# Group-norm inverse square root moved from VectorE to GpSimd in both stages, using a power operation and one refinement step

A Trainium2 kernel in raw Bass, reviewed for correctness before it was run.

## The reference

~~~python
import numpy as np
import jax
import jax.numpy as jnp
def _softmax(x, axis=-1):
    return jax.nn.softmax(x, axis=axis)
def _gelu(x):
    return jax.nn.gelu(x, approximate=True)
def _silu(x):
    return jax.nn.silu(x)
def _sigmoid(x):
    return jax.nn.sigmoid(x)
def _layernorm(x, axis=-1, eps=1e-5):
    m = jnp.mean(x, axis=axis, keepdims=True)
    v = jnp.var(x, axis=axis, keepdims=True)
    return (x - m) / jnp.sqrt(v + eps)
def _scatter_add(tgt, idx, src, axis=0):
    return tgt.at[idx].add(src)
def _segment_sum(src, seg, n):
    return jax.ops.segment_sum(src, seg, n)
kernel_name = 'mk_conv_preact_d2_conv_nchw512_f38dea'
def setup_inputs(seed: int = 0):
    np.random.seed(seed)
    _w = jnp.asarray
    def _rec_inputs():
        import jax
        import jax.numpy as jnp
        _gk = jax.random.key(seed)
        x = -0.0002928 + 1 * jax.random.normal(jax.random.fold_in(_gk, 1), (8, 512, 32, 32), jnp.float32)
        return x
    x = _rec_inputs()
    def _L0_conv_setup():
        import jax, jax.numpy as jnp
        import numpy as np
        NUM_HEADS = 8
        key = jax.random.key(seed)
        ks = jax.random.split(key, 7)
        C = 512
        x = jax.random.normal(ks[0], (8, C, 32, 32), dtype=jnp.float32)
        s = 1.0 / np.sqrt(C)
        Wq = jax.random.normal(ks[1], (C, C), dtype=jnp.float32) * s
        bq = jax.random.normal(ks[2], (C,), dtype=jnp.float32) * 0.02
        Wk = jax.random.normal(ks[3], (C, C), dtype=jnp.float32) * s
        bk = jax.random.normal(ks[4], (C,), dtype=jnp.float32) * 0.02
        Wv = jax.random.normal(ks[5], (C, C), dtype=jnp.float32) * s
        bv = jax.random.normal(ks[6], (C,), dtype=jnp.float32) * 0.02
        return {'x': x, 'Wq': Wq, 'bq': bq, 'Wk': Wk, 'bk': bk, 'Wv': Wv, 'bv': bv}
    _L0_conv_all = _L0_conv_setup()
    _L0_conv_in = {k: v for k, v in _L0_conv_all.items() if k in ('Wq', 'bq', 'Wk', 'bk', 'Wv', 'bv', )}
    del _L0_conv_all
    def _L1_conv_setup():
        import jax, jax.numpy as jnp
        import numpy as np
        from jax import lax
        def _get_mu(x):
            bs, depth, h, w = x.shape
            ix = jnp.arange(1, h + 1, dtype=x.dtype).reshape(1, 1, h, 1)
            iy = jnp.arange(1, w + 1, dtype=x.dtype).reshape(1, 1, 1, w)
            sumX = jnp.maximum(x.sum((2, 3)), 1e-09)
            mu_x = jnp.maximum(jnp.round((ix * x).sum((2, 3)) / sumX), 1.0)
            mu_y = jnp.maximum(jnp.round((iy * x).sum((2, 3)) / sumX), 1.0)
            lin = jnp.linspace(-1.0, 1.0, h, dtype=x.dtype)
            mu_xg = lin[(mu_x - 1.0).astype(jnp.int32)]
            mu_yg = lin[(mu_y - 1.0).astype(jnp.int32)]
            return (mu_xg, mu_yg)
        def _get_mask(x, mask_weight, filt):
            bs, depth, h, w = x.shape
            mu_x, mu_y = _get_mu(x)
            posX = jnp.linspace(-1.0, 1.0, h, dtype=x.dtype).reshape(1, 1, h, 1)
            posY = jnp.linspace(-1.0, 1.0, w, dtype=x.dtype).reshape(1, 1, 1, w)
            m = jnp.abs(posX - mu_x[:, :, None, None]) + jnp.abs(posY - mu_y[:, :, None, None])
            m = 1.0 - m * mask_weight.reshape(1, depth, 1, 1)
            m = jnp.maximum(m, -1.0)
            m = jnp.where(filt.reshape(1, depth, 1, 1) == 1.0, m, 1.0)
            return m
        key = jax.random.key(seed)
        k1, k2, k3, k4 = jax.random.split(key, 4)
        bs, depth, h, w = (32, 512, 28, 28)
        out_c, kh, kw = (512, 3, 3)
        x = jax.random.uniform(k1, (bs, depth, h, w), dtype=jnp.float32)
        weight = jax.random.normal(k2, (out_c, depth, kh, kw), dtype=jnp.float32) * 0.02
        bias = jax.random.normal(k3, (out_c,), dtype=jnp.float32) * 0.02
        mask_weight = jax.random.uniform(k4, (depth,), dtype=jnp.float32)
        filt = jnp.ones((depth, 1), dtype=jnp.float32)
        return {'x': x, 'weight': weight, 'bias': bias, 'mask_weight': mask_weight, 'filter': filt, 'padding': 1}
    _L1_conv_all = _L1_conv_setup()
    _L1_conv_in = {k: v for k, v in _L1_conv_all.items() if k in ('weight', 'bias', 'mask_weight', 'filter', )}
    del _L1_conv_all
    return {
        "x": x,
        "L0_conv_Wq": _L0_conv_in["Wq"],
        "L0_conv_bq": _L0_conv_in["bq"],
        "L0_conv_Wk": _L0_conv_in["Wk"],
        "L0_conv_bk": _L0_conv_in["bk"],
        "L0_conv_Wv": _L0_conv_in["Wv"],
        "L0_conv_bv": _L0_conv_in["bv"],
        "L1_conv_weight": _L1_conv_in["weight"],
        "L1_conv_bias": _L1_conv_in["bias"],
        "L1_conv_mask_weight": _L1_conv_in["mask_weight"],
        "L1_conv_filter": _L1_conv_in["filter"],
    }
def reference(x, L0_conv_Wq, L0_conv_bq, L0_conv_Wk, L0_conv_bk, L0_conv_Wv, L0_conv_bv, L1_conv_weight, L1_conv_bias, L1_conv_mask_weight, L1_conv_filter):
    import jax
    import jax.numpy as jnp
    def _L0_conv_ref(x, Wq, bq, Wk, bk, Wv, bv):
        import jax, jax.numpy as jnp
        import numpy as np
        NUM_HEADS = 8
        B, C, W, H = x.shape
        hd = C // NUM_HEADS
        S = W * H
        t = x.reshape(B, C, S).transpose(0, 2, 1)
        q = t @ Wq.T + bq
        k = t @ Wk.T + bk
        v = t @ Wv.T + bv
        q = q.reshape(B * NUM_HEADS, S, hd)
        k = k.reshape(B * NUM_HEADS, S, hd)
        v = v.reshape(B * NUM_HEADS, S, hd)
        scores = jnp.einsum('gqd,gkd->gqk', q, k) / jnp.sqrt(jnp.asarray(hd, x.dtype))
        attn = jax.nn.softmax(scores, axis=-1)
        wv = jnp.einsum('gqk,gkd->gqd', attn, v)
        wv = wv.reshape(B, S, NUM_HEADS, hd).transpose(0, 2, 3, 1)
        return wv.reshape(B, C, W, H)
    def _L1_conv_ref(x, weight, bias, mask_weight, filter, padding):
        import jax, jax.numpy as jnp
        import numpy as np
        from jax import lax
        def _get_mu(x):
            bs, depth, h, w = x.shape
            ix = jnp.arange(1, h + 1, dtype=x.dtype).reshape(1, 1, h, 1)
            iy = jnp.arange(1, w + 1, dtype=x.dtype).reshape(1, 1, 1, w)
            sumX = jnp.maximum(x.sum((2, 3)), 1e-09)
            mu_x = jnp.maximum(jnp.round((ix * x).sum((2, 3)) / sumX), 1.0)
            mu_y = jnp.maximum(jnp.round((iy * x).sum((2, 3)) / sumX), 1.0)
            lin = jnp.linspace(-1.0, 1.0, h, dtype=x.dtype)
            mu_xg = lin[(mu_x - 1.0).astype(jnp.int32)]
            mu_yg = lin[(mu_y - 1.0).astype(jnp.int32)]
            return (mu_xg, mu_yg)
        def _get_mask(x, mask_weight, filt):
            bs, depth, h, w = x.shape
            mu_x, mu_y = _get_mu(x)
            posX = jnp.linspace(-1.0, 1.0, h, dtype=x.dtype).reshape(1, 1, h, 1)
            posY = jnp.linspace(-1.0, 1.0, w, dtype=x.dtype).reshape(1, 1, 1, w)
            m = jnp.abs(posX - mu_x[:, :, None, None]) + jnp.abs(posY - mu_y[:, :, None, None])
            m = 1.0 - m * mask_weight.reshape(1, depth, 1, 1)
            m = jnp.maximum(m, -1.0)
            m = jnp.where(filt.reshape(1, depth, 1, 1) == 1.0, m, 1.0)
            return m
        mask = _get_mask(x, mask_weight, filter)
        x_relu = jnp.maximum(x * mask, 0.0)
        out = lax.conv_general_dilated(x_relu, weight, window_strides=(1, 1), padding=[(padding, padding), (padding, padding)], dimension_numbers=('NCHW', 'OIHW', 'NCHW'))
        return out + bias.reshape(1, -1, 1, 1)
    def _gn(v, G=32, eps=1e-5):
        B_, C_, H_, W_ = v.shape
        g = v.reshape(B_, G, C_ // G, H_, W_)
        m = jnp.mean(g, axis=(2, 3, 4), keepdims=True)
        s = jnp.var(g, axis=(2, 3, 4), keepdims=True)
        return ((g - m) / jnp.sqrt(s + eps)).reshape(v.shape)
    def _ln_c(v, eps=1e-6):
        m = jnp.mean(v, axis=1, keepdims=True)
        s = jnp.var(v, axis=1, keepdims=True)
        return (v - m) / jnp.sqrt(s + eps)
    def _ln_t(v, eps=1e-5):
        m = jnp.mean(v, axis=-1, keepdims=True)
        s = jnp.var(v, axis=-1, keepdims=True)
        return (v - m) / jnp.sqrt(s + eps)
    def _to_tokens(v):
        B_, C_, H_, W_ = v.shape
        return v.reshape(B_, C_, H_ * W_).transpose(0, 2, 1)
    def _from_tokens(t, like):
        B_, C_, H_, W_ = like.shape
        return t.transpose(0, 2, 1).reshape(B_, C_, H_, W_)
    x = x + _L0_conv_ref(_gn(x), L0_conv_Wq, L0_conv_bq, L0_conv_Wk, L0_conv_bk, L0_conv_Wv, L0_conv_bv)
    x = x + _L1_conv_ref(_gn(x), L1_conv_weight, L1_conv_bias, L1_conv_mask_weight, L1_conv_filter, 1)
    return x
_drawn_inputs = setup_inputs
def setup_inputs(seed=0):
    import zlib
    import numpy as np
    out = dict(_drawn_inputs(seed))
    spreads = {'L1_conv_filter': (1.0, 0.2)}
    factors = {'L0_conv_bq': 50.886, 'L0_conv_bk': 38.867, 'L0_conv_bv': 8.0, 'L1_conv_bias': 3.924}
    for name, (base, spread) in spreads.items():
        noise = np.random.default_rng([zlib.crc32(name.encode()), seed]).standard_normal(out[name].shape)
        drawn = base * np.exp(spread * noise) if base else spread * noise
        out[name] = jnp.asarray(drawn.astype(out[name].dtype))
    for name, factor in factors.items():
        out[name] = (out[name] * factor).astype(out[name].dtype)
    return out
~~~

## The kernel before

This version passed the check below.

Parts that the change does not touch are left out, as marked.

~~~python
from contextlib import ExitStack
import concourse.bass as bass
from concourse import mybir
F32 = mybir.dt.float32
F16 = mybir.dt.float16
I32 = mybir.dt.int32
ALU = mybir.AluOpType
ACT = mybir.ActivationFunctionType
AX = mybir.AxisListType
P = 128
B, C, HW = 8, 512, 32
S = HW * HW
NC = C // P
HALF = 512
TOK = 128
D = 64
SEG = C // D
HPI = S // TOK
HPH = HALF // TOK
GRP = 16
WSCALE = 256.0
EPS = 1e-5
ROUND = 12582912.0
MAGIC = float(0x5F3759DF)
UNITS = SEG
MAX_QUOTA = [2, 3, 3, 3, 3, 2, 0, 0]
C_ID, C_GRP, C_ONE, C_ROWI, C_ROWP, C_COLI, C_COLP, C_END = 0, 128, 256, 320, 354, 388, 424, 460
UC = 192
UNIT_SLOTS = (1, 2, 4, 5)
UQ = B * len(UNIT_SLOTS)
PAIRS = B // 2
K8 = 2 * NC
PW = HW + 2
TJ = HW // 4
BLK = PW * (TJ + 1)
RK = 4 * BLK
NPOS = 6
U_AT = (0, 2, 3, 4, 5, 1)
VN = K8 * PW * TJ
B_Q, B_K, B_CONV, B_MASKW, B_FILT = 0, 4, 8, 12, 16
class Count:
    def __init__(self, per):
        self.n, self.per, self.i, self.entry = 0, per, None, 0
    def loop(self, i):
        self.i, self.entry = i, self.n
    def done(self, passes):
        assert self.n - self.entry == self.per, (self.n - self.entry, self.per)
        self.i, self.n = None, self.entry + self.per * passes
    def value(self):
        return self.n if self.i is None else self.i * self.per + self.n
def bank_turn(n, period, banks=3):
    left = (0, 4, 2)[period % banks]
    def bank_of(k):
        k %= period
        return k % banks if k < period - left else (k - period) % 2
    return bank_of(n), next(d for d in range(1, period) if bank_of(n - d) == bank_of(n))
def ring_items(u, nxt, prev, v_units, stat):
    first = sum(MAX_QUOTA[:u])
    tiles = [("max", first + k) for k in range(MAX_QUOTA[u])] if nxt else []
    at = {"a": tiles[0:1], "b": tiles[1:2], "c": tiles[2:]}
    at["d"] = [("value", u // 2)] if v_units and u % 2 else []
    if nxt and u == UNITS - 2:
        at["d"].append(("shift", 0))
    if u in stat:
        at["d"].append(("stat", stat.index(u)))
    if prev and u == 2:
        at["d"].append(("den", 0))
    if prev == "direct":
        at["d"] = [x for x in at["d"] if x[0] != "den"]
    return at
def stat_units(s, more):
    if more:
        return (4, 6) if s == 1 else ()
    return (3, 5) if s == 3 else ()
def den_direct(s, more):
    return not more and s >= HPH
FIRST_ORDER = (0, 2, 1, 3)
def build(nc, x, wqT, wkT, wvT, chan, bv, wcu, const, out):
    x_img = x.rearrange("b (c p) s -> b p c s", p=P)
    out_img = out.rearrange("b (c p) s -> b p c s", p=P)
    x1 = nc.dram_tensor("x1_scratch", (B, C, S), F32, kind="Internal").ap()
    u_dram = nc.dram_tensor("u_scratch", (P, NPOS * 2, UQ * UC), F16, kind="Internal").ap()
    u_unit = u_dram.rearrange("p a (q n) -> q p a n", n=UC)
    x1_pair = x1.rearrange("(g i) (c p) s -> g c p i s", p=P, i=2)
    out_pair = out.rearrange("(g i) (c p) s -> g c p i s", p=P, i=2)
    recip_row = nc.dram_tensor("recip_scratch", (2, 512), F32, kind="Internal").ap()
    x1_img = x1.rearrange("b (c p) s -> b p c s", p=P)
    top = ExitStack()
    with top:
        def sem(name):
            return top.enter_context(nc.semaphore(name))
        def sb(stack, name, shape, dt):
            return stack.enter_context(nc.sbuf_tensor(name, shape, dt))
        cst = sb(top, "cst", [P, C_END], F32)
        prm = sb(top, "prm", [P, 20], F32)
        bn = sb(top, "bn", [P, K8, 2, 6], F32)
        mv = sb(top, "mv", [P, K8, 2], F32)
        gmv = sb(top, "gmv", [P, K8, 2], F32)
        dm = sb(top, "dm", [P, K8], F32)
        ve = sb(top, "ve", [P, K8], F32)
        nt = sb(top, "nt", [P, 2, K8], F32)
        rstd = sb(top, "rstd", [P, K8], F32)
        nbias = sb(top, "nbias", [P, K8], F32)
        mxy = sb(top, "mxy", [P, 4, K8], F32)
        mwf = sb(top, "mwf", [P, NC], F32)
        ident = cst[:, C_ID:C_ID + P]
        grp = cst[:, C_GRP:C_GRP + P]
        ones = cst[:, C_ONE:C_ONE + D]
        bank = [top.enter_context(nc.psum_tensor(f"bank{k}", [P, 512], F32)) for k in range(8)]
        sc_bank = bank[0:3]
        v_ring = bank[3:6]
        pv_bank = bank[6]
        qk_bank = bank[7]
        s_const = sem("const_loaded")
        s_stat = sem("stat_step")
        s_passed = sem("passed")
        s1 = {n: sem(n) for n in (
            "w_loaded0", "w_loaded1", "w_hi_done", "w_split", "x_loaded", "x_first0", "x_first1", "x_first2",
            "x_first3", "xr_loaded0", "xr_loaded1", "kb_clear", "xn_ready", "xn_hi", "xn_split",
            "qk_ready", "qk_out", "qk_full", "qk_split", "qk_moved", "ring_full", "ring_free",
            "min_done", "shift_sent", "shift_row", "scores_full", "exp_done", "pv_done", "sum0", "sum1",
            "u_in", "u_act", "u_pool",
            "u_out0", "u_out1", "u_out2", "den_full", "pv_out", "den_out", "den_in", "recip_done", "recip_out", "recip_in", "o_done", "resid_done", "x1_stored", "value_out")}
        def statistics(dve, signal, step, cols):
            def chain(ins):
                ins.then_inc(signal, 1)
                step.n += 1
            def sync():
                dve.wait_ge(signal, step.value())
            def moments(k, half, src):
                chain(dve.bn_stats(bn[:, k, half], src))
            def aggregate():
                sync()
                dve.sem_inc(s_passed, 1)
                for k in range(cols):
                    chain(dve.bn_aggr(mv[:, k], bn[:, k]))
            def centre(src, release):
                chain(dve.tensor_copy(gmv[:, 0:cols].rearrange("p c k -> p (c k)"), src[:, 0:2 * cols]))
                sync()
                dve.sem_inc(release, 1)
                chain(dve.tensor_tensor(dm[:, 0:cols], mv[:, 0:cols, 0], gmv[:, 0:cols, 0], ALU.subtract))
                sync()
                chain(dve.tensor_tensor(dm[:, 0:cols], dm[:, 0:cols], dm[:, 0:cols], ALU.mult))
            def finish(src, release):
                v, t0, t1, rs = ve[:, 0:cols], nt[:, 0, 0:cols], nt[:, 1, 0:cols], rstd[:, 0:cols]
                chain(dve.scalar_tensor_tensor(out=v, in0=src[:, 0:cols], scalar=EPS, in1=gmv[:, 0:cols, 1],
                                               op0=ALU.add, op1=ALU.add))
                sync()
                dve.sem_inc(release, 1)
                chain(dve.tensor_scalar(t0.bitcast(I32), v.bitcast(I32), 1, None, ALU.logical_shift_right))
                sync()
                chain(dve.tensor_scalar(rs.bitcast(I32), t0.bitcast(I32), -1.0, MAGIC, ALU.mult, ALU.add))
                for _ in range(4):
                    sync()
                    chain(dve.tensor_tensor(t0, rs, rs, ALU.mult))
                    sync()
                    chain(dve.scalar_tensor_tensor(out=t1, in0=t0, scalar=-0.5, in1=v,
                                                   op0=ALU.mult, op1=ALU.mult))
                    sync()
                    chain(dve.scalar_tensor_tensor(out=rs, in0=t1, scalar=1.5, in1=rs,
                                                   op0=ALU.add, op1=ALU.mult))
                sync()
                chain(dve.scalar_tensor_tensor(out=nbias[:, 0:cols], in0=gmv[:, 0:cols, 0], scalar=-1.0, in1=rs,
                                               op0=ALU.mult, op1=ALU.mult))
            return moments, aggregate, centre, finish
        def stat_steps(cols):
            return 2 * cols, 3 * cols, 3 * cols + 3, 3 * cols + 3 + 3 + 12 + 1
        _, STAT_AGG, STAT_DEV, STAT_STEPS = stat_steps(NC)
        S2_MOM, S2_AGG, S2_DEV, S2_STEPS = stat_steps(K8)
        def statistics_sum(pe, dst, k, cols):
            if k == 0:
                return pe.matmul(dst[:, 0:2 * cols], grp, mv[:, 0:cols].rearrange("p c k -> p (c k)"),
                                 start=True, stop=True)
            return pe.matmul(dst[:, 0:cols], grp, dm[:, 0:cols], start=True, stop=True)
        st1 = ExitStack()
        xs = sb(st1, "xs", [P, NC, HALF], F32)
        w_hi = sb(st1, "w_hi", [P, 3, NC, C], F16)
        w_lo = sb(st1, "w_lo", [P, 3, NC, C], F16)
        xn32 = sb(st1, "xn32", [P, HALF], F32)
        xn_hi = sb(st1, "xn_hi", [P, 2, NC, HALF], F16)
        xn_lo = sb(st1, "xn_lo", [P, 2, NC, HALF], F16)
        bv_row = sb(st1, "bv_row", [P, C], F32)
        qk_hi = sb(st1, "qk_hi", [P, 2, NC, HALF], F16)
        qk_lo = sb(st1, "qk_lo", [P, 2, NC, HALF], F16)
        qk32 = sb(st1, "qk32", [P, 2, HALF], F32)
        val, xr, k_a, q_a, k_b, q_b = ([] for _ in range(6))
        for half in range(2):
            if half == 1:
                u_g = sb(st1, "u_g", [P, 3, UC], F32)
                u_t = sb(st1, "u_t", [P, 2, UC], F32)
                u_w = [sb(st1, f"u_w{n}", [P, 2, 2, UC], F16) for n in range(3)]
            own = [(val, "val", [P, HPH, C], F32), (xr, "xr", [P, NC, HALF], F32)] + [
                (v, name, [P, SEG, HALF], F16) for v, name in ((k_a, "k_a"), (q_a, "q_a"), (k_b, "k_b"), (q_b, "q_b"))]
            for v, name, shape, dt in own if half == 0 else own[2:] + own[:2]:
                v.append(sb(st1, f"{name}{half}", shape, dt))
        prob = sb(st1, "prob", [P, 8, 512], F32)
        psum_acc = sb(st1, "prob_sum", [P, 2, 2, 512], F32)
        nmax = sb(st1, "nmax", [P, SEG, 2], F32)
        nmin = sb(st1, "nmin", [P, SEG], F32)
        shift = sb(st1, "shift", [SEG, 2, TOK], F16)
        pv_sb = sb(st1, "pv_sb", [P, 512], F32)
        den_sb = sb(st1, "den_sb", [P, 512], F32)
        den_col = sb(st1, "den_col", [P, 8], F32)
        recip_col = sb(st1, "recip_col", [P, 8], F32)
        q_av, q_bv = ([v[half][:].rearrange("p (j e) t -> p e j t", e=2) for half in range(2)] for v in (q_a, q_b))
        stage = prob[:].rearrange("p (a k) n -> p a k n", a=2)
        PER_RING = HPI * (16 + 1 + 1) + 2 * HPH + 2
        def tokens(s):
            return s // HPH, slice((s % HPH) * TOK, (s % HPH + 1) * TOK)
        st1.close()
        st2 = top.enter_context(ExitStack())
        tile2 = [sb(st2, f"tile2_{n}", [P, 2, S], F32) for n in range(2)]
        r_mem = sb(st2, "r_mem", [P, K8 * RK + TJ + 1], F32)
        tab_mem = sb(st2, "tab_mem", [P, 4, K8, 4 * (TJ + 1)], F32)
        t_a = sb(st2, "t_a", [P, VN], F32)
# ... lines 216 to 227 left out
        NV, NU = len(v_ring2), len(u_slab)
# ... lines 229 to 232 left out
        QR = K8 * PW
        d_of = [r_left[:, 3 * QR - 1:4 * QR - 1, 0:TJ]] + [r_row[:, q * QR:(q + 1) * QR, 0:TJ] for q in range(4)] \
            + [r_row[:, 0:QR, 1:TJ + 1]]
        rows, cols, wrow, wcol = (tab_mem[:, k] for k in range(4))
        rows, wrow = rows[:, :, 0:PW], wrow[:, :, 0:PW]
        mask_v = [v[:, 0:RK].rearrange("p (q n) -> p q n", q=4) for v in (t_a, t_b)]
        def v_view(v):
            return v.rearrange("p (k h w) -> p k h w", k=K8, h=PW)
        def v_rows(v):
            return v.rearrange("p (r w) -> p r w", w=TJ)
        s2 = {n: sem(n) for n in (
            "u_loaded0", "u_loaded1", "u_loaded2", "u_loaded3", "u_used", "tile_in0", "tile_in1", "stat2_step",
            "sum2_full", "sum2_free", "pad_clear", "mask_step", "tables", "r_normed", "mask_out", "mask_used",
            "relu_done", "v_step", "v_made", "v_cast", "v_split", "conv_full", "free0", "free1", "y_step",
            "final_done", "res_in0", "res_in1", "y_stored0", "y_stored1", "tile_stored0", "tile_stored1")}
        def bank_at(pos, co):
            return bank[4 * (pos % 2) + co]
        def free_sem(pos):
            return s2[f"free{pos % 2}"]
        def freed(pair, pos, co):
            return 12 * pair + 4 * (pos // 2) + co + 1
        block = top.enter_context(nc.Block())
        @block.sync
        def _(sp):
            for c in range(NC):
# ... lines 258 to 261 left out
            sp.dma_start(bv_row[:], bv.partition_broadcast(P)).then_inc(s_const, 16)
            for n, (k, w) in enumerate(((1, wkT), (0, wqT), (2, wvT))):
                if n == 2:
                    sp.wait_ge(s1["w_split"], 1)
                sp.dma_start(stage[:, n % 2], w.rearrange("(c p) n -> p c n", p=P)).then_inc(s1[f"w_loaded{n % 2}"], 16)
            for c in range(NC):
                sp.wait_ge(s1[f"x_first{c}"], 32)
            sp.sem_inc(s1["xr_loaded0"], 16)
            def move_qk(which, t, half, first=False):
                sp.wait_ge(s1["qk_split"], 2 + 8 * t + 4 * (which + 1))
                if not first:
                    sp.sem_inc(s_passed, 1)
                    sp.wait_ge(s1["exp_done"], 4 + 64 * (t - 1))
# ... lines 275 to 307 left out
            def load_x(img, n):
                if n == 0:
                    sp.wait_ge(s1["xn_hi"], 8 * img)
                if n in (1, 2):
                    sp.wait_ge(s_stat, img * STAT_STEPS + NC * n)
                if n == 3:
                    sp.wait_ge(s1["xn_hi"], 8 * img + 4)
                half = n % 2
                sp.dma_start(xs[:], x_img[img][:, :, half * HALF:(half + 1) * HALF]).then_inc(s1["x_loaded"], 16)
            def load_tile(pair, n):
                if n < 2 and pair > 0:
                    sp.wait_ge(s2["r_normed"], K8 * (pair - 1) + 2 * (n + 3))
                if 2 <= n < 6:
                    place = FIRST_ORDER.index(n - 2) if pair == 0 else n - 2
                    sp.wait_ge(s2["stat2_step"], S2_STEPS * pair + 4 * (place + 1))
                if n >= 6:
                    sp.wait_ge(s2["r_normed"], K8 * pair + 2 * (n - 5))
# ... lines 325 to 335 left out
            def slot(img, s, prev=True, nxt=True, more=True, ahead=True):
# ... lines 337 to 371 left out
                if s == 0 and not ahead:
                    sp.wait_ge(s1["xn_hi"], 8 * B)
                    sp.wait_ge(s1["x1_stored"], 16 + 16 * 4)
                    load_tile(0, 0)
# ... lines 376 to 398 left out
            for n in range(3):
                sp.sem_inc(s1[f"u_out{n}"], 16)
            sp.wait_ge(s1["kb_clear"], 6)
            move_qk(0, 0, 0, first=True)
            move_qk(1, 0, 0, first=True)
# ... lines 404 to 480 left out
        def _(pe):
            ring = Count(PER_RING)
            def take():
                b, ago = bank_turn(ring.n, PER_RING)
                if ring.n >= ago:
                    pe.wait_ge(s1["ring_free"], ring.value() + 3 - ago)
                dst = v_ring[b]
                ring.n += 1
                return dst
            def stat_item(img, k):
                dst = take()
                pe.wait_ge(s_stat, img * STAT_STEPS + (STAT_AGG, STAT_DEV)[k])
                statistics_sum(pe, dst, k, NC).then_inc(s1["ring_full"], 1)
            def first_pair_stat(k):
                dst = take()
                pe.wait_ge(s2["stat2_step"], (S2_AGG, S2_DEV)[k])
                statistics_sum(pe, dst, k, K8).then_inc(s1["ring_full"], 1)
            def project_qk(t, half, which, j, first=False):
                w = 1 - which
                pe.wait_ge(s1["xn_split"], 2 + 4 * (t + 1))
                dst = qk_bank
                if first:
# ... lines 503 to 513 left out
            def project_value(t, half, g):
                pe.wait_ge(s1["xn_split"], 2 + 4 * (t + 1))
                dst = take()
                steps = [(a, b, c) for c in range(NC) for a, b in
# ... lines 518 to 638 left out
            def group_sum(pair, k):
                pe.wait_ge(s2["stat2_step"], S2_STEPS * pair + (S2_AGG, S2_DEV)[k])
                pe.wait_ge(free_sem(k), freed(pair - 1, k, NC - 1))
                statistics_sum(pe, bank_at(k, NC - 1), k, K8).then_inc(s2["sum2_full"], 1)
# ... lines 643 to 687 left out
        def _(act):
            def normed(img, half, c, first=False):
                k = 4 * half + c
                act.wait_ge(s_stat, (img + 1) * STAT_STEPS)
                dst = xn32
                if first:
                    dst = psum_acc[:, c // 2, c % 2]
                    if half == 1:
                        act.wait_ge(s1["xn_split"], k - 1)
                    src = xs[:, c] if half else xr[0][:, c]
                else:
                    act.wait_ge(s1["x_loaded"], 64 * img - 16 * (1 - half))
                    act.wait_ge(s1["xn_split"], img * 8 + k + 2)
                    src = xs[:, c]
                act.activation(dst[:], src, ACT.Identity,
                               bias=nbias[:, c:c + 1], scale=rstd[:, c:c + 1]).then_inc(s1["xn_ready"], 1)
                act.activation(xn_hi[:, half, c], src, ACT.Identity,
                               bias=nbias[:, c:c + 1], scale=rstd[:, c:c + 1]).then_inc(s1["xn_hi"], 1)
            def qk_evacuate(t, which, j, first=False):
                act.wait_ge(s1["qk_ready"], 8 * t + 4 * which + j + 1)
# ... lines 708 to 716 left out
            def exp_tile(h, s, u, e, added=True):
# ... lines 718 to 721 left out
                act.activation(prob[:, (2 * u + e) % 8], sc_bank[bank_turn(s * 16 + 2 * u + e, 16 * HPI)[0]][:], ACT.Exp,
                               scale=float(D) ** -0.5).then_inc(s1["exp_done"], 1)
            def evacuate_pv(h):
                act.wait_ge(s1["pv_done"], 8 + 16 * (h + 1))
# ... lines 726 to 766 left out
            def slot(img, s, prev=True, more=True):
# ... lines 768 to 770 left out
                for u in range(UNITS):
# ... lines 772 to 788 left out
                    if not more:
                        if s == 3 and u >= 6 or s == 4 and u in (0, 1, 3, 4, 6, 7):
                            if s == 3 and u == 6:
                                act.wait_ge(s2["stat2_step"], S2_STEPS)
                                act.wait_ge(s2["pad_clear"], 3)
                            norm_tile(0, u - 6 if s == 3 else (2, 3, 0, 4, 5, 0, 6, 7)[u])
# ... lines 795 to 829 left out
            for pair in range(PAIRS):
# ... lines 831 to 839 left out
                if more:
                    act.wait_ge(s2["stat2_step"], S2_STEPS * (pair + 2))
                    act.wait_ge(s2["v_made"], g + 6)
                    for n in range(K8):
# ... lines 844 to 846 left out
                if more:
                    for n in range(K8):
                        relu(pair + 1, n)
                    for n in range(3):
                        cast_v(g + 6 + n)
        @block.gpsimd
        def _(pool):
            def add_tile(h, s, kc):
                pool.wait_ge(s1["exp_done"], 4 + 16 * h + 2 * kc + 2)
                acc = psum_acc[:, s % 2, 1]
                pool.wait_ge(s1["sum1"], 7 + 7 * h + kc - 1)
                in0 = prob[:, 1] if kc == 1 else acc
                nc.gpsimd.tensor_tensor(acc, in0, prob[:, (2 * kc + 1) % 8], ALU.add).then_inc(s1["sum1"], 1)
            def divide(h):
                pool.wait_ge(s1["pv_out"], 1 + h + 1)
                pool.wait_ge(s1["recip_in"], 32 * (h + 1))
                nc.gpsimd.tensor_tensor(den_sb[:], pv_sb[:], den_sb[:], ALU.mult).then_inc(s1["o_done"], 1)
            def residual(h, s):
                half, tok = tokens(s)
                pool.wait_ge(s1["o_done"], 1 + h + 1)
                o_v = den_sb[:].rearrange("p (j t) -> p j t", t=TOK)
                nc.gpsimd.tensor_tensor(xr[half][:, :, tok], xr[half][:, :, tok], o_v, ALU.add)\
                    .then_inc(s1["resid_done"], 1)
            def unit_first(q):
                pool.wait_ge(s1["u_act"], 6 * q + 2)
                nc.gpsimd.tensor_tensor(u_w[0][:, :, 1], u_g[:, 0:2], u_w[0][:, :, 0], ALU.subtract)\
                    .then_inc(s1["u_pool"], 1)
                nc.gpsimd.tensor_tensor(u_t[:, 0], u_g[:, 0], u_g[:, 1], ALU.add).then_inc(s1["u_pool"], 1)
                pool.wait_ge(s1["u_pool"], 9 * q + 9 + 2)
                nc.gpsimd.tensor_tensor(u_t[:, 1], u_t[:, 0], u_g[:, 2], ALU.subtract).then_inc(s1["u_pool"], 1)
                nc.gpsimd.tensor_tensor(u_t[:, 0], u_t[:, 0], u_g[:, 2], ALU.add).then_inc(s1["u_pool"], 1)
            def unit_second(q):
                pool.wait_ge(s1["u_act"], 6 * q + 5)
                nc.gpsimd.tensor_tensor(u_w[1][:, :, 1], u_t[:], u_w[1][:, :, 0], ALU.subtract)\
                    .then_inc(s1["u_pool"], 1)
                nc.gpsimd.tensor_tensor(u_g[:, 0], u_g[:, 0], u_g[:, 1], ALU.add).then_inc(s1["u_pool"], 1)
                pool.wait_ge(s1["u_pool"], 9 * q + 9 + 6)
                nc.gpsimd.tensor_tensor(u_t[:, 1], u_g[:, 0], u_g[:, 2], ALU.subtract).then_inc(s1["u_pool"], 1)
                nc.gpsimd.tensor_tensor(u_t[:, 0], u_g[:, 0], u_g[:, 2], ALU.add).then_inc(s1["u_pool"], 1)
            def unit_third(q):
                pool.wait_ge(s1["u_act"], 6 * q + 6)
                nc.gpsimd.tensor_tensor(u_w[2][:, :, 1], u_t[:], u_w[2][:, :, 0], ALU.subtract)\
                    .then_inc(s1["u_pool"], 1)
            def mask_tile(pair, n):
                if n == 0:
                    pool.wait_ge(s2["tables"], pair + 1)
                    if pair > 0:
                        pool.wait_ge(s2["v_made"], NPOS * pair)
                if n >= 2:
                    pool.wait_ge(s2["mask_used"], K8 * pair + n - 1)
                wide = [P, 4, PW, TJ + 1]
                nc.gpsimd.tensor_tensor(
                    mask_v[n % 2].rearrange("p q (h w) -> p q h w", h=PW), wrow[:, n].unsqueeze(1).unsqueeze(3).broadcast_to(wide),
                    wcol[:, n].rearrange("p (q w) -> p q w", q=4).unsqueeze(2).broadcast_to(wide), ALU.subtract)\
                    .then_inc(s2["mask_out"], 1)
            def slot(img, s, prev=True, more=True):
                h = img * HPI + s
                for u in range(UNITS):
                    if not more:
                        if s == 3 and u == 4:
                            pool.wait_ge(s1["qk_moved"], 192 * 2 * B)
                            pool.wait_ge(s1["value_out"], B * HPI)
                            nc.gpsimd.memset(r_row[:, :, TJ:TJ + 1], 0.0).then_inc(s2["pad_clear"], 1)
                            nc.gpsimd.memset(r_blk[:, :, 0:TJ], 0.0).then_inc(s2["pad_clear"], 1)
                            nc.gpsimd.memset(r_blk[:, :, BLK - TJ - 1:BLK - 1], 0.0).then_inc(s2["pad_clear"], 1)
                        if s == 5 and u >= 5:
                            mask_tile(0, u - 5)
                        if s == 6 and u < 5:
                            mask_tile(0, u + 3)
                    if u == 0 and prev and not den_direct(s - 1, more):
                        add_tile(h - 1, (s - 1) % HPI, SEG - 1)
                    if u >= 2 and not den_direct(s, more):
                        add_tile(h, s, u - 1)
                    if u == 6 and prev:
                        divide(h - 1)
                    if u == 7 and prev:
                        if s % HPH == 1:
                            pool.wait_ge(s1[f"xr_loaded{s // HPH}"], 16 * (img + 1))
                        residual(h - 1, (s - 1) % HPI)
                    if s in UNIT_SLOTS:
                        q = len(UNIT_SLOTS) * img + UNIT_SLOTS.index(s)
                        if u == 3:
                            unit_first(q)
                        if u == 5:
                            unit_second(q)
                        if u == 7:
                            unit_third(q)
            for half in range(2):
                nc.gpsimd.memset(k_b[half][D:P], 0.0).then_inc(s1["kb_clear"], 1)
                nc.gpsimd.memset(q_b[half][D:P], 0.0).then_inc(s1["kb_clear"], 1)
            pool.wait_ge(s1["kb_clear"], 4)
            for half in range(2):
                nc.gpsimd.memset(k_b[half][D:D + 1], 8.0).then_inc(s1["kb_clear"], 1)
            pool.sem_inc(s1["sum1"], 7)
            pool.sem_inc(s1["u_pool"], 9)
            pool.sem_inc(s1["resid_done"], 1)
            slot(0, 0, prev=False)
            with pool.Fori(0, B - 2) as i:
                for s in range(1, HPI):
                    slot(i, s)
                slot(i + 1, 0)
            for s in range(1, HPI):
                slot(B - 2, s)
            slot(B - 1, 0)
            for s in range(1, HPI):
                slot(B - 1, s, more=False)
            divide(B * HPI - 1)
            residual(B * HPI - 1, HPI - 1)
            for pair in range(1, PAIRS):
                for n in range(K8):
                    mask_tile(pair, n)
        @block.vector
        def _(dve):
            ring = Count(PER_RING)
            step = Count(STAT_STEPS)
            def item():
                dve.wait_ge(s1["ring_full"], ring.value() + 1)
                src = v_ring[bank_turn(ring.n, PER_RING)[0]]
                ring.n += 1
                return src
            step2 = Count(0)
            moments, aggregate, centre, finish = statistics(dve, s_stat, step, NC)
            moments2, aggregate2, centre2, finish2 = statistics(dve, s2["stat2_step"], step2, K8)
            def split_norm(img, half, c, first=False):
                src = psum_acc[:, c // 2, c % 2] if first else xn32[:]
                k = 4 * half + c
                dve.wait_ge(s1["xn_ready"], img * 8 + k + 1)
                dve.wait_ge(s1["xn_hi"], img * 8 + k + 1)
                dve.tensor_tensor(xn_lo[:, half, c], src, xn_hi[:, half, c], ALU.subtract)\
                    .then_inc(s1["xn_split"], 1)
            def split_qk(t, which, j):
                n = 8 * t + 4 * which + j
                dve.wait_ge(s1["qk_full"], n + 1)
                dve.wait_ge(s1["qk_out"], 1 + n + 1)
                dve.tensor_tensor(qk_lo[:, which, j], qk32[:, j % 2], qk_hi[:, which, j], ALU.subtract)\
                    .then_inc(s1["qk_split"], 1)
            def add_tile(h, s, kc):
                dve.wait_ge(s1["exp_done"], 4 + 16 * h + 2 * kc + 1)
                acc = psum_acc[:, s % 2, 0]
                dve.wait_ge(s1["sum0"], 7 + 7 * h + kc - 1)
                in0 = prob[:, 0] if kc == 1 else acc
                dve.tensor_tensor(acc, in0, prob[:, (2 * kc) % 8], ALU.add).then_inc(s1["sum0"], 1)
            def max_item(h, m):
                src = item()
                if m == 0:
                    dve.wait_ge(s1["min_done"], h)
                dve.tensor_reduce(nmax[:, m // 2, m % 2:m % 2 + 1], src[:], AX.X, ALU.max, negate=True)\
                    .then_inc(s1["ring_free"], 1)
                if m == 15:
                    dve.wait_ge(s1["ring_free"], 2 + ring.value())
                    dve.tensor_tensor(nmin[:], nmax[:, :, 0], nmax[:, :, 1], ALU.min).then_inc(s1["min_done"], 1)
            def shift_item(h, s):
                src = item()
                if s > 0:
                    dve.wait_ge(s1["shift_row"], 16 * (h - 1))
                dve.tensor_scalar(shift[:, s % 2], src[0:SEG, 0:TOK], 0.125, None, ALU.mult)\
                    .then_inc(s1["shift_sent"], 1)
                dve.wait_ge(s1["shift_sent"], h + 1)
                dve.sem_inc(s1["ring_free"], 1)
            def value_item(h, half, g):
                src = item()
                dve.scalar_tensor_tensor(out=val[half][:, g], in0=src[:], scalar=1.0 / WSCALE, in1=bv_row[:],
                                         op0=ALU.mult, op1=ALU.add).then_inc(s1["value_out"], 1)
                dve.wait_ge(s1["value_out"], h + 1)
                dve.sem_inc(s1["ring_free"], 1)
# ... lines 1012 to 1034 left out
            def chain(ins):
                ins.then_inc(s2["mask_step"], 1)
                mstep.n += 1
            def sync():
                dve.wait_ge(s2["mask_step"], mstep.n)
            def tile_moments(pair, c):
# ... lines 1041 to 1047 left out
            def table(lo, n):
                return cst[:, lo:lo + n].unsqueeze(1).broadcast_to([P, K8, n])
            def over(v, n):
                return v.unsqueeze(2).broadcast_to([P, K8, n])
            def sums(pair, n):
                dve.wait_ge(s2["r_normed"], K8 * pair + n + 1)
                chain(dve.tensor_reduce(rows[:, n], r_k[:, n].rearrange("p q h w -> p h q w"), AX.XY, ALU.add))
                chain(dve.tensor_reduce(cols[:, n].rearrange("p (q w) -> p q w", q=4),
                                        r_k[:, n].rearrange("p q h w -> p q w h"), AX.X, ALU.add))
            def make_tables():
                sync()
                chain(dve.tensor_tensor(wrow, rows, table(C_ROWI, PW), ALU.mult))
                chain(dve.tensor_tensor(wcol, cols, table(C_COLI, 4 * (TJ + 1)), ALU.mult))
                chain(dve.tensor_reduce(mxy[:, 2], rows, AX.X, ALU.add))
                sync()
                chain(dve.tensor_reduce(mxy[:, 0], wrow, AX.X, ALU.add))
                chain(dve.tensor_reduce(mxy[:, 1], wcol, AX.X, ALU.add))
                chain(dve.tensor_scalar(mxy[:, 2], mxy[:, 2], 1e-9, None, ALU.max))
                sync()
                chain(dve.reciprocal(mxy[:, 3], mxy[:, 2]))
                sync()
                for a in range(2):
                    chain(dve.tensor_tensor(mxy[:, a], mxy[:, a], mxy[:, 3], ALU.mult))
                sync()
                chain(dve.tensor_scalar(mxy[:, 0:2], mxy[:, 0:2], 1.0, float(HW), ALU.max, ALU.min))
                sync()
                chain(dve.tensor_scalar(mxy[:, 0:2], mxy[:, 0:2], ROUND, ROUND, ALU.add, ALU.subtract))
                sync()
                chain(dve.tensor_scalar(mxy[:, 0:2], mxy[:, 0:2], 2.0 / (HW - 1), -1.0 - 2.0 / (HW - 1),
                                        ALU.mult, ALU.add))
                sync()
                chain(dve.tensor_tensor(wrow, table(C_ROWP, PW), over(mxy[:, 0], PW), ALU.subtract))
# ... lines 1080 to 1094 left out
            def mask_tile(pair, n):
                dve.wait_ge(s2["mask_out"], K8 * pair + n + 1)
                v = r_flat[:, n]
                dve.scalar_tensor_tensor(out=v, in0=mask_v[n % 2], scalar=-1.0, in1=v,
                                         op0=ALU.max, op1=ALU.mult).then_inc(s2["mask_used"], 1)
            def v_chain(ins):
                ins.then_inc(s2["v_step"], 1)
# ... lines 1102 to 1171 left out
            def final(pair, co):
# ... lines 1173 to 1176 left out
                dve.scalar_tensor_tensor(out=v, in0=y[:, co].rearrange("p k n -> p n k"),
                                         scalar=prm[:, B_CONV + co:B_CONV + co + 1], in1=v,
                                         op0=ALU.add, op1=ALU.add).then_inc(s2["final_done"], 1)
            def slot(img, s, prev=True, nxt=True, more=True, ahead=True):
                h = img * HPI + s
# ... lines 1182 to 1268 left out
            for n, k in enumerate((1, 0, 2)):
                dve.wait_ge(s1[f"w_loaded{n % 2}"], 16 * (n // 2 + 1))
                hi, lo = (t_[:, k].rearrange("p c n -> p (c n)") for t_ in (w_hi, w_lo))
                src = stage[:, n % 2].rearrange("p c n -> p (c n)")
                dve.tensor_scalar(hi, src, WSCALE, None, ALU.mult).then_inc(s1["w_hi_done"], 1)
                dve.wait_ge(s1["w_hi_done"], n + 1)
                dve.scalar_tensor_tensor(out=lo, in0=src, scalar=WSCALE, in1=hi,
                                         op0=ALU.mult, op1=ALU.subtract).then_inc(s1["w_split"], 1)
                if n == 0:
                    for c in range(NC):
# ... lines 1279 to 1358 left out
_INS = ["x", "wqT", "wkT", "wvT", "chan", "bv", "wcu", "const"]
# ... lines 1360 to 1372 left out
def kernel(**inputs):
# ... lines 1374 to 1392 left out
    args = [nc.dram_tensor(k, arrays[k].shape, mybir.dt.from_np(arrays[k].dtype), kind="ExternalInput").ap()
            for k in _INS]
    out = nc.dram_tensor("out", (B, C, S), F32, kind="ExternalOutput").ap()
# ... lines 1396 to 1399 left out
~~~

## The change

The bit-trick start and four Newton rounds that VectorE ran for each set of group statistics are removed. VectorE stops once `ve` holds variance plus epsilon. GpSimd then raises `ve` to the power -0.5, refines it with one Newton step, and writes `rstd` and `nbias` in eight chained instructions on the same step semaphore. This shortens VectorE's serial chain and uses GpSimd time between its attention additions. Both stages share one `root` helper and a small constant tile, `fixed`.

~~~diff
--- before.py
+++ after.py
@@ -20,9 +20,9 @@
 GRP = 16
 WSCALE = 256.0
 EPS = 1e-5
 ROUND = 12582912.0
-MAGIC = float(0x5F3759DF)
+ROOT_STEPS = 8
 UNITS = SEG
 MAX_QUOTA = [2, 3, 3, 3, 3, 2, 0, 0]
 C_ID, C_GRP, C_ONE, C_ROWI, C_ROWP, C_COLI, C_COLP, C_END = 0, 128, 256, 320, 354, 388, 424, 460
 UC = 192
@@ -102,8 +102,9 @@
         rstd = sb(top, "rstd", [P, K8], F32)
         nbias = sb(top, "nbias", [P, K8], F32)
         mxy = sb(top, "mxy", [P, 4, K8], F32)
         mwf = sb(top, "mwf", [P, NC], F32)
+        fixed = sb(top, "fixed", [P, 3, K8], F32)
         ident = cst[:, C_ID:C_ID + P]
         grp = cst[:, C_GRP:C_GRP + P]
         ones = cst[:, C_ONE:C_ONE + D]
         bank = [top.enter_context(nc.psum_tensor(f"bank{k}", [P, 512], F32)) for k in range(8)]
@@ -115,9 +116,9 @@
         s_stat = sem("stat_step")
         s_passed = sem("passed")
         s1 = {n: sem(n) for n in (
             "w_loaded0", "w_loaded1", "w_hi_done", "w_split", "x_loaded", "x_first0", "x_first1", "x_first2",
-            "x_first3", "xr_loaded0", "xr_loaded1", "kb_clear", "xn_ready", "xn_hi", "xn_split",
+            "x_first3", "xr_loaded0", "xr_loaded1", "kb_clear", "fixed_set", "xn_ready", "xn_hi", "xn_split",
             "qk_ready", "qk_out", "qk_full", "qk_split", "qk_moved", "ring_full", "ring_free",
             "min_done", "shift_sent", "shift_row", "scores_full", "exp_done", "pv_done", "sum0", "sum1",
             "u_in", "u_act", "u_pool",
             "u_out0", "u_out1", "u_out2", "den_full", "pv_out", "den_out", "den_in", "recip_done", "recip_out", "recip_in", "o_done", "resid_done", "x1_stored", "value_out")}
@@ -141,33 +142,38 @@
                 chain(dve.tensor_tensor(dm[:, 0:cols], mv[:, 0:cols, 0], gmv[:, 0:cols, 0], ALU.subtract))
                 sync()
                 chain(dve.tensor_tensor(dm[:, 0:cols], dm[:, 0:cols], dm[:, 0:cols], ALU.mult))
             def finish(src, release):
-                v, t0, t1, rs = ve[:, 0:cols], nt[:, 0, 0:cols], nt[:, 1, 0:cols], rstd[:, 0:cols]
-                chain(dve.scalar_tensor_tensor(out=v, in0=src[:, 0:cols], scalar=EPS, in1=gmv[:, 0:cols, 1],
+                chain(dve.scalar_tensor_tensor(out=ve[:, 0:cols], in0=src[:, 0:cols], scalar=EPS, in1=gmv[:, 0:cols, 1],
                                                op0=ALU.add, op1=ALU.add))
                 sync()
                 dve.sem_inc(release, 1)
-                chain(dve.tensor_scalar(t0.bitcast(I32), v.bitcast(I32), 1, None, ALU.logical_shift_right))
-                sync()
-                chain(dve.tensor_scalar(rs.bitcast(I32), t0.bitcast(I32), -1.0, MAGIC, ALU.mult, ALU.add))
-                for _ in range(4):
-                    sync()
-                    chain(dve.tensor_tensor(t0, rs, rs, ALU.mult))
-                    sync()
-                    chain(dve.scalar_tensor_tensor(out=t1, in0=t0, scalar=-0.5, in1=v,
-                                                   op0=ALU.mult, op1=ALU.mult))
-                    sync()
-                    chain(dve.scalar_tensor_tensor(out=rs, in0=t1, scalar=1.5, in1=rs,
-                                                   op0=ALU.add, op1=ALU.mult))
-                sync()
-                chain(dve.scalar_tensor_tensor(out=nbias[:, 0:cols], in0=gmv[:, 0:cols, 0], scalar=-1.0, in1=rs,
-                                               op0=ALU.mult, op1=ALU.mult))
+                step.n += ROOT_STEPS
             return moments, aggregate, centre, finish
         def stat_steps(cols):
-            return 2 * cols, 3 * cols, 3 * cols + 3, 3 * cols + 3 + 3 + 12 + 1
+            return 2 * cols, 3 * cols, 3 * cols + 3, 3 * cols + 3 + 1 + ROOT_STEPS
         _, STAT_AGG, STAT_DEV, STAT_STEPS = stat_steps(NC)
         S2_MOM, S2_AGG, S2_DEV, S2_STEPS = stat_steps(K8)
+        def root(signal, start, cols):
+            g = nc.gpsimd
+            v, t, rs, nb = ve[:, 0:cols], nt[:, 0, 0:cols], rstd[:, 0:cols], nbias[:, 0:cols]
+            done = start - ROOT_STEPS
+            g.wait_ge(signal, done)
+            g.tensor_tensor(rs, v, fixed[:, 0, 0:cols], ALU.pow).then_inc(signal, 1)
+            g.wait_ge(signal, done + 1)
+            g.tensor_tensor(t, rs, rs, ALU.mult).then_inc(signal, 1)
+            g.wait_ge(signal, done + 2)
+            g.tensor_tensor(t, t, v, ALU.mult).then_inc(signal, 1)
+            g.wait_ge(signal, done + 3)
+            g.tensor_tensor(t, t, fixed[:, 0, 0:cols], ALU.mult).then_inc(signal, 1)
+            g.wait_ge(signal, done + 4)
+            g.tensor_tensor(t, t, fixed[:, 1, 0:cols], ALU.add).then_inc(signal, 1)
+            g.wait_ge(signal, done + 5)
+            g.tensor_tensor(rs, rs, t, ALU.mult).then_inc(signal, 1)
+            g.wait_ge(signal, done + 6)
+            g.tensor_tensor(nb, gmv[:, 0:cols, 0], rs, ALU.mult).then_inc(signal, 1)
+            g.wait_ge(signal, done + 7)
+            g.tensor_tensor(nb, nb, fixed[:, 2, 0:cols], ALU.mult).then_inc(signal, 1)
         def statistics_sum(pe, dst, k, cols):
             if k == 0:
                 return pe.matmul(dst[:, 0:2 * cols], grp, mv[:, 0:cols].rearrange("p c k -> p (c k)"),
                                  start=True, stop=True)
@@ -930,11 +936,22 @@
                         if u == 5:
                             unit_second(q)
                         if u == 7:
                             unit_third(q)
+                    if s == 1 and u == 6 and more:
+                        root(s_stat, (img + 2) * STAT_STEPS, NC)
+                    if s == 3 and u == 5 and not more:
+                        root(s2["stat2_step"], S2_STEPS, K8)
             for half in range(2):
                 nc.gpsimd.memset(k_b[half][D:P], 0.0).then_inc(s1["kb_clear"], 1)
                 nc.gpsimd.memset(q_b[half][D:P], 0.0).then_inc(s1["kb_clear"], 1)
+                if half == 0:
+                    pool.wait_ge(s1["kb_clear"], 2)
+                    for k, value in enumerate((-0.5, 1.5, -1.0)):
+                        nc.gpsimd.memset(fixed[:, k], value).then_inc(s1["fixed_set"], 1)
+                    pool.wait_ge(s1["fixed_set"], 3)
+                    root(s_stat, STAT_STEPS, NC)
+                    pool.wait_ge(s_stat, STAT_STEPS)
             pool.wait_ge(s1["kb_clear"], 4)
             for half in range(2):
                 nc.gpsimd.memset(k_b[half][D:D + 1], 8.0).then_inc(s1["kb_clear"], 1)
             pool.sem_inc(s1["sum1"], 7)
@@ -952,8 +969,9 @@
                 slot(B - 1, s, more=False)
             divide(B * HPI - 1)
             residual(B * HPI - 1, HPI - 1)
             for pair in range(1, PAIRS):
+                root(s2["stat2_step"], S2_STEPS * (pair + 1), K8)
                 for n in range(K8):
                     mask_tile(pair, n)
         @block.vector
         def _(dve):
~~~

## The check

The check is the build for the chip, then a run in the instruction-level simulator with its race detector on. The run must end, and the outputs must be finite and agree with the reference within bounds. The ways it can end:

A. it passes
B. a data race: two accesses to the same memory (SBUF, PSUM or DRAM) that nothing orders, a PSUM bank conflict among them
C. a semaphore race: a wait that different increments can meet, or an increment or clear that is not ordered with a wait and can change what the wait sees
D. deadlock or hang: instructions wait on each other for ever, whether the build finds the cycle, the simulator stops, or the run times out
E. NaN or inf turns up in an output or on the way
F. wrong values: finite, but they differ from the reference by more than the check allows
G. a read of memory that was never written or still holds another tile's data, or an access out of bounds
H. the build refuses the kernel: no space, an operand or instruction that the hardware rules do not allow, or a check of the builder such as low-precision accumulation
I. the chip stops the program with an error

## The review, before the run

**Step counts.**
- Stage 1 has 4 columns: 8 moments, 4 aggregates, 3 in `centre`, 1 in `finish` and 8 in `root`, which is 24. `STAT_STEPS` is 12+3+1+8 = 24.
- Stage 2 has 8 columns: 16+8+3+1+8 = 36, which equals `S2_STEPS`.
- `step.n += ROOT_STEPS` keeps VectorE's counter level, so the `Count.done` assertion holds.
- `root` starts at `start - ROOT_STEPS`, which is 16 or 28 within a set. That is exactly the increment of the `ve` write.

**Two engines on one semaphore.** This is dangerous if VectorE begins the next set's moments while GpSimd is still counting.
- Stage 1: `load_x(img, 0)` waits `xn_hi` at `8 * img`. Each `normed` before it waited `s_stat` at `(img + 1) * STAT_STEPS` for its own image. The next tile, and so its moments, arrives only after GpSimd's 24th increment.
- Stage 2: `load_tile(pair, 0)` waits `r_normed` at `K8 * (pair - 1) + 6`. ScalarE reaches that only after `S2_STEPS * pair`.
- The increments are therefore totally ordered: VectorE, GpSimd, VectorE.

**Buffers.**
- `ve` and `gmv`: VectorE writes, GpSimd reads. The wait on `done` orders the read, and the load chain above orders the next overwrite.
- `rstd` and `nbias`: GpSimd rewrites them only after a new set's moments. In stage 1 those follow all eight `xn_hi`. In stage 2, `load_tile(pair, 1)` needs all eight `r_normed` of the previous pair.
- Stage 1 to stage 2: the first tile load waits `xn_hi` at `8 * B`, so image 7 is finished.
- GpSimd after GpSimd: the Trainium skill's "GPSIMD Engine Reference" says consecutive Pool instructions are not a barrier between cores. Each step in `root` waits for the one before, and `fixed` is covered by `fixed_set` at 3.

**Trips.**
- `root(s_stat, (img + 2) * STAT_STEPS, NC)` covers images 1 to 6 in the loop (i = 0..5) and image 7 in the `B - 2` tail. Image 0 is in the prelude.
- `more=False` selects the first pair's stage 2 root. Pairs 1 to 3 run it before their `mask_tile`.

**Deadlock.**
- In slot 1, `stat_units` gives units 4 and 6. GpSimd blocks at unit 6, after `add_tile` 5 and `divide`.
- The eight `prob` slots hold four units. With additions through 5 done, ScalarE can fill units 6, 7 and the next slot's 0 and 1, so TensorE and VectorE reach the second statistic.
- In the last image, slot 3, the statistics are at units 3 and 5. GpSimd blocks at unit 5, and ScalarE first needs the result at unit 6.
- The prelude root needs `x_first`, the `s_const` loads, VectorE and TensorE. The `sum1`, `u_pool` and `resid_done` seeds and the later `kb_clear` increments feed consumers downstream of normalisation.
- For later pairs, `mask_tile` of the old pair precedes `root` of the new one. In the visible code, VectorE first depends on the new root through `sums`.

**Numerics.** The refinement is `rs * (1.5 - 0.5 * rs * rs * v)`, the standard step. `nbias` is `-mean * rs`. `v` is a variance plus 1e-5, so the power is finite. Operands are full 128-partition fp32 SBUF tiles of equal shape, with no PSUM operand on GpSimd.

**Least trusted places.**
- Space: stage 1 sums to 209,824 bytes per partition. The top tensors were 2,768 and `fixed` adds 96, giving 212,688. The Trainium skill's "SBUF — State Buffer" gives about 208 KiB usable. The margin is about 100 bytes with 32-byte rounding. Stage 2's total is partly hidden. `fixed` sits below both stacks, so their relative overlap does not move.
- Legality: `ALU.pow` in a GpSimd `tensor_tensor` is new here, and no shown line proves the build accepts it.

Neither doubt becomes a definite failure. Every ordering suspicion was closed by a wait.

A 0.72, B 0.04, C 0.04, D 0.04, E 0.01, F 0.02, G 0.01, H 0.11, I 0.01

Forecast: A

## The result

The version passed the check. It also gave the right result on a Trainium2 chip.

## An earlier try

An earlier version of this change failed with a data race:

~~~text
RaceCondition: Serialization hazard (Pool instruction with Q7 core 0 writing SBUF partitions 64-79 then Pool instruction with Q7 core 4 writing SBUF partitions 64-79): the earlier instruction is Pool instruction #6 and engine Pool is only synchronized with Pool instructions through #4 when the current instruction issues; two Q7 cores both reading, or both writing, the same 16 SBUF partitions at the same time can corrupt data and hang the Pool engine (seen on trn2 hardware). Make the Pool engine wait for the earlier instruction's completion before it issues the current one.
Earlier instruction:
I-12549 :  PL Memset out=[dt.float16@q_b0_set+262144:[[4096, 64], [1, 4096]]] mode=Const constant=0  update:S[kb_clear]++1
Current instruction:
I-12550 :  PL Memset out=[dt.float32@expo_set:[[8, 128], [1, 8]]] mode=Const constant=3204448256  update:S[expo_set]++1
~~~

From that version to this one:

~~~diff
--- before.py
+++ after.py
@@ -15,19 +15,19 @@
 TOK = 128
 D = 64
 SEG = C // D
 HPI = S // TOK
 HPH = HALF // TOK
 GRP = 16
 WSCALE = 256.0
 EPS = 1e-5
 ROUND = 12582912.0
-ROOT_STEPS = 7
+ROOT_STEPS = 8
 UNITS = SEG
 MAX_QUOTA = [2, 3, 3, 3, 3, 2, 0, 0]
 C_ID, C_GRP, C_ONE, C_ROWI, C_ROWP, C_COLI, C_COLP, C_END = 0, 128, 256, 320, 354, 388, 424, 460
 UC = 192
 UNIT_SLOTS = (1, 2, 4, 5)
 UQ = B * len(UNIT_SLOTS)
 PAIRS = B // 2
 K8 = 2 * NC
 PW = HW + 2
@@ -97,33 +97,33 @@
         mv = sb(top, "mv", [P, K8, 2], F32)
         gmv = sb(top, "gmv", [P, K8, 2], F32)
         dm = sb(top, "dm", [P, K8], F32)
         ve = sb(top, "ve", [P, K8], F32)
         nt = sb(top, "nt", [P, 2, K8], F32)
         rstd = sb(top, "rstd", [P, K8], F32)
         nbias = sb(top, "nbias", [P, K8], F32)
         mxy = sb(top, "mxy", [P, 4, K8], F32)
         mwf = sb(top, "mwf", [P, NC], F32)
-        expo = sb(top, "expo", [P, K8], F32)
+        fixed = sb(top, "fixed", [P, 3, K8], F32)
         ident = cst[:, C_ID:C_ID + P]
         grp = cst[:, C_GRP:C_GRP + P]
         ones = cst[:, C_ONE:C_ONE + D]
         bank = [top.enter_context(nc.psum_tensor(f"bank{k}", [P, 512], F32)) for k in range(8)]
         sc_bank = bank[0:3]
         v_ring = bank[3:6]
         pv_bank = bank[6]
         qk_bank = bank[7]
         s_const = sem("const_loaded")
         s_stat = sem("stat_step")
         s_passed = sem("passed")
         s1 = {n: sem(n) for n in (
             "w_loaded0", "w_loaded1", "w_hi_done", "w_split", "x_loaded", "x_first0", "x_first1", "x_first2",
-            "x_first3", "xr_loaded0", "xr_loaded1", "kb_clear", "expo_set", "xn_ready", "xn_hi", "xn_split",
+            "x_first3", "xr_loaded0", "xr_loaded1", "kb_clear", "fixed_set", "xn_ready", "xn_hi", "xn_split",
             "qk_ready", "qk_out", "qk_full", "qk_split", "qk_moved", "ring_full", "ring_free",
             "min_done", "shift_sent", "shift_row", "scores_full", "exp_done", "pv_done", "sum0", "sum1",
             "u_in", "u_act", "u_pool",
             "u_out0", "u_out1", "u_out2", "den_full", "pv_out", "den_out", "den_in", "recip_done", "recip_out", "recip_in", "o_done", "resid_done", "x1_stored", "value_out")}
         def statistics(dve, signal, step, cols):
             def chain(ins):
                 ins.then_inc(signal, 1)
                 step.n += 1
             def sync():
@@ -152,31 +152,33 @@
         def stat_steps(cols):
             return 2 * cols, 3 * cols, 3 * cols + 3, 3 * cols + 3 + 1 + ROOT_STEPS
         _, STAT_AGG, STAT_DEV, STAT_STEPS = stat_steps(NC)
         S2_MOM, S2_AGG, S2_DEV, S2_STEPS = stat_steps(K8)
         def root(signal, start, cols):
             g = nc.gpsimd
             v, t, rs, nb = ve[:, 0:cols], nt[:, 0, 0:cols], rstd[:, 0:cols], nbias[:, 0:cols]
             done = start - ROOT_STEPS
             g.wait_ge(signal, done)
-            g.tensor_tensor(rs, v, expo[:, 0:cols], ALU.pow).then_inc(signal, 1)
+            g.tensor_tensor(rs, v, fixed[:, 0, 0:cols], ALU.pow).then_inc(signal, 1)
             g.wait_ge(signal, done + 1)
             g.tensor_tensor(t, rs, rs, ALU.mult).then_inc(signal, 1)
             g.wait_ge(signal, done + 2)
             g.tensor_tensor(t, t, v, ALU.mult).then_inc(signal, 1)
             g.wait_ge(signal, done + 3)
-            g.tensor_scalar(t, t, -0.5, 1.5, ALU.mult, ALU.add).then_inc(signal, 1)
+            g.tensor_tensor(t, t, fixed[:, 0, 0:cols], ALU.mult).then_inc(signal, 1)
             g.wait_ge(signal, done + 4)
+            g.tensor_tensor(t, t, fixed[:, 1, 0:cols], ALU.add).then_inc(signal, 1)
+            g.wait_ge(signal, done + 5)
             g.tensor_tensor(rs, rs, t, ALU.mult).then_inc(signal, 1)
-            g.wait_ge(signal, done + 5)
+            g.wait_ge(signal, done + 6)
             g.tensor_tensor(nb, gmv[:, 0:cols, 0], rs, ALU.mult).then_inc(signal, 1)
-            g.wait_ge(signal, done + 6)
-            g.tensor_scalar(nb, nb, -1.0, None, ALU.mult).then_inc(signal, 1)
+            g.wait_ge(signal, done + 7)
+            g.tensor_tensor(nb, nb, fixed[:, 2, 0:cols], ALU.mult).then_inc(signal, 1)
         def statistics_sum(pe, dst, k, cols):
             if k == 0:
                 return pe.matmul(dst[:, 0:2 * cols], grp, mv[:, 0:cols].rearrange("p c k -> p (c k)"),
                                  start=True, stop=True)
             return pe.matmul(dst[:, 0:cols], grp, dm[:, 0:cols], start=True, stop=True)
         st1 = ExitStack()
         xs = sb(st1, "xs", [P, NC, HALF], F32)
         w_hi = sb(st1, "w_hi", [P, 3, NC, C], F16)
         w_lo = sb(st1, "w_lo", [P, 3, NC, C], F16)
@@ -937,21 +939,24 @@
                             unit_third(q)
                     if s == 1 and u == 6 and more:
                         root(s_stat, (img + 2) * STAT_STEPS, NC)
                     if s == 3 and u == 5 and not more:
                         root(s2["stat2_step"], S2_STEPS, K8)
             for half in range(2):
                 nc.gpsimd.memset(k_b[half][D:P], 0.0).then_inc(s1["kb_clear"], 1)
                 nc.gpsimd.memset(q_b[half][D:P], 0.0).then_inc(s1["kb_clear"], 1)
                 if half == 0:
-                    nc.gpsimd.memset(expo[:], -0.5).then_inc(s1["expo_set"], 1)
-                    pool.wait_ge(s1["expo_set"], 1)
+                    pool.wait_ge(s1["kb_clear"], 2)
+                    for k, value in enumerate((-0.5, 1.5, -1.0)):
+                        nc.gpsimd.memset(fixed[:, k], value).then_inc(s1["fixed_set"], 1)
+                    pool.wait_ge(s1["fixed_set"], 3)
                     root(s_stat, STAT_STEPS, NC)
+                    pool.wait_ge(s_stat, STAT_STEPS)
             pool.wait_ge(s1["kb_clear"], 4)
             for half in range(2):
                 nc.gpsimd.memset(k_b[half][D:D + 1], 8.0).then_inc(s1["kb_clear"], 1)
             pool.sem_inc(s1["sum1"], 7)
             pool.sem_inc(s1["u_pool"], 9)
             pool.sem_inc(s1["resid_done"], 1)
             slot(0, 0, prev=False)
             with pool.Fori(0, B - 2) as i:
                 for s in range(1, HPI):
~~~

## Which parts matter

Each of these was run through the same check:

- the change without its part at lines 937 to 956 (from `pool.wait_ge(s1["kb_clear"], 4)`) of the kernel before: deadlocked ("DeadlockException: Deadlock detected! / simulate(): machine quiescent with 37 timeline(s) still parked — deadlock: /   core 0 I-1094: parked on DeviceAcquire { device: Engine { engine: PE, component: WAIT_STAGE }, role: OTHER, parts: DeviceParts { mask: 65535, mode: 0 } }")

## Why

**The half-height clears beside the full-height writes.** The earlier try decides this place. There, the clear `nc.gpsimd.memset(q_b[half][D:P], 0.0)` for half 0 was followed by a 128-partition memset of -0.5 with no wait between them.

The tool reported core 0 writing partitions 64-79 for the first and core 4 writing the same partitions for the second. The tensors differ, so no bytes overlap. What collides is two cores on one 16-partition block.

In this version `pool.wait_ge(s1["kb_clear"], 2)` stands before the `fixed` memsets. By then `kb_clear` has had exactly two increments, from `k_b[0]` and `q_b[0]`.

The reverse seam is the last write of `nb`, at full height, followed by the clear of `k_b[1]`, at half height. `pool.wait_ge(s_stat, STAT_STEPS)` closes it, because the 24th increment is that write's own. No run took out either wait alone, so the need for the second follows from the tool's rule and was not run.

**The image-0 `root`.** One run left out the insertions at lines 937 to 956. By line count these are the prelude block and the `root` call of the pair loop; the two calls inside `slot` stay.

It deadlocked with TensorE parked. The likely chain, in code order, is as follows. VectorE's `finish` brings `s_stat` to 16 for image 0. No instruction then adds the last eight. ScalarE's `normed` waits `act.wait_ge(s_stat, (img + 1) * STAT_STEPS)`, which is 24. VectorE's `split_norm` waits for `xn_ready`, and TensorE's projections wait for `xn_split`. This is a missing increment and not a cycle. The tool text does not name the semaphore.

**Two engines counting on one semaphore.** VectorE skips the eight steps with `step.n += ROOT_STEPS`, and GpSimd supplies them.
- Stage 1: 12 + 3 + 1 + 8 = 24.
- Stage 2: 24 + 3 + 1 + 8 = 36.

The next image's first load waits `xn_hi` at `8 * img`, and each `normed` waited for the full 24 per image. In stage 2, `load_tile(pair, 0)` waits `r_normed` at `K8 * (pair - 1) + 6`, which ScalarE reaches only after the full 36. So VectorE's next increments cannot mix with GpSimd's. An incrementing instruction added to `root` without raising `ROOT_STEPS` would make every later absolute count wrong (not run).

**`ve`, `gmv`, `rstd`, `nbias`.** `root` first waits for `start - ROOT_STEPS`, the increment of the `ve` write. Each later step waits for the one before, so no step reads a result that is still being written. The same load waits keep the next set from overwriting `ve` or `gmv` early, and they, together with `load_tile(pair, 1)` in stage 2, which needs all eight `r_normed` of the previous pair, keep `rstd` and `nbias` intact until every normalisation has read them.

**Position in the GpSimd stream.** For images 1 to 7, stage 1 calls `root` at unit 6 of slot 1, after that unit's `add_tile` and `divide`. The first stage 2 call is at unit 5 of slot 3 of the last image, one unit before ScalarE's first wait at `S2_STEPS`. A later position than ScalarE's need could block ScalarE and, through it, GpSimd's own inputs (not run).

**Numerics and space.** The steps form `rs * (1.5 - 0.5 * rs * rs * v)` and then `-mean * rs`. The passing run shows that the build takes `ALU.pow`, that the memory fits and that the values agree.

**Not settled.** Nothing shows why the two `tensor_scalar` steps of the earlier try became `tensor_tensor`, nor how accurate `pow` is before the refinement step.

## On a chip

This version also gave the right result on a Trainium2 chip, so `pow` on GpSimd and its refinement are adequate there for these inputs. The core-against-core hazard depends on timing, and one right run would not by itself show it absent; its absence here rests on the race detector's passing run and on the code's explicit waits.

## The review in hindsight

The forecast was right. The step that carried it was the count of `s_stat` and `stat2_step` together with the load waits: "The increments are therefore totally ordered: VectorE, GpSimd, VectorE."

There is one real gap. Under "GpSimd after GpSimd" the review applied the rule only to the steps inside `root`, and added that "`fixed` is covered by `fixed_set` at 3". It did not look at the seams where `k_b[half][D:P]` and `q_b[half][D:P]`, on partitions 64-127, stand next to full-height writes. The earlier try failed at the first of these.

The code showed both seams closed, by `pool.wait_ge(s1["kb_clear"], 2)` and `pool.wait_ge(s_stat, STAT_STEPS)`. The review names neither wait, so "Every ordering suspicion was closed by a wait" covers the suspicions it raised and not these seams.

## What to carry to other kernels

When work is added to the GpSimd stream, compare the start partition and height of each instruction with those of every GpSimd instruction that no wait separates from it. A half-height operand can put a different Q7 core on the same 16 partitions as a full-height one, and with no wait between them the race detector refused that even for writes to different tensors. Check the seam on both sides of the inserted block. When part of a counted chain moves to another engine, confirm that every set, the first included, still gets its full number of increments.
